# A change to a kernel

A Trainium2 kernel in raw Bass. Each change is traced through the code before it is run; then its result is given, and at the end why.

## The inputs

From the reference program:

~~~python
kernel_name = 'mk_perceiver_d1_seqx_r4_7192e1'
~~~

The reference program's inputs, by name, type and shape:

~~~text
x: float32 [8, 64, 256]
ctx_1024: float32 [8, 1601, 256]
L0_xattn_Wq: float32 [256, 256]
L0_xattn_bq: float32 [256]
L0_xattn_Wk: float32 [256, 256]
L0_xattn_bk: float32 [256]
L0_xattn_Wv: float32 [256, 256]
L0_xattn_bv: float32 [256]
L0_xattn_Wo: float32 [256, 256]
L0_xattn_bo: float32 [256]
L0_attn_Wq: float32 [256, 256]
L0_attn_bq: float32 [256]
L0_attn_Wk: float32 [256, 256]
L0_attn_bk: float32 [256]
L0_attn_Wv: float32 [256, 256]
L0_attn_bv: float32 [256]
L0_ffn_centroids: float32 [8, 256]
L0_ffn_routing_bias: float32 [8]
L0_ffn_Wfc_r: float32 [8, 1024, 256]
L0_ffn_Wproj_r: float32 [8, 256, 1024]
L0_ffn_Wfc_sh: float32 [2, 1024, 256]
L0_ffn_Wproj_sh: float32 [2, 256, 1024]
~~~

## The kernel

This version passes the check below. Parts that the changes do not touch are left out, as marked.

~~~python
from contextlib import ExitStack
import concourse.bass as bass
from concourse import mybir
ALU = mybir.AluOpType
ACT = mybir.ActivationFunctionType
AX_X = mybir.AxisListType.X
F32 = mybir.dt.float32
F32R = mybir.dt.float32r
U32 = mybir.dt.uint32
P = 128
D = 256
C = D // P
B, SQ, KV = 8, 64, 1601
T = B // 2
N = B * SQ
F = 1024
J = F // P
SHARED, ROUTED, TOP = 2, 8, 2
KT = -(-KV // P)
KREM = KV - (KT - 1) * P
BANK = 512
SCH = -(-KV // BANK)
TG = -(-KT // 4)
STEP_W = C * P + D
EPS = 1e-5
SCALE = 1.0 / 16.0
MASKED = -3.0e38
OVER = (TOP * N - ROUTED) // P
SLOTS = ROUTED + OVER
RING = 4
LEAD = 3
HALF = N // 2
UNITS = 2 * SHARED * J
XWQT, XWKT, XWVT, XWO, AWQ, AWK, AWVT = range(7)
XBQ, XBK, XBV, ABQ, ABK, CENT = range(6)
NCOLS = CENT + ROUTED
EARLY_W = (5, 6, 3)
def scols(ch):
    return slice(ch * BANK, min(KV, (ch + 1) * BANK))
def plan():
    order = []
    for t in range(T - 1):
        c = t - 1
        chain = (lambda *names: [(name, c) for name in names]) if c >= 0 else (lambda *names: [])
        early = EARLY_W[t]
        order += [("T", t, 0), ("T", t, 1), *([("xn3T", c - 1)] if c >= 1 else []), ("T", t, 2), *chain("mixT"),
                  ("T", t, 3), *chain("proj", "norm2"), *([("W", t, 0, early)] if early else []),
                  ("S", t + 1, 0), *chain("xn2T"), ("S", t + 1, 1), *chain("tq"), ("S", t + 1, 2),
                  *chain("sc", "exp2"), ("S", t + 1, 3), *chain("v"), ("exp", t + 1, 0), ("exp", t + 1, 1),
                  ("W", t, early, early + 2), *chain("probT"), ("exp", t + 1, 2), ("exp", t + 1, 3),
                  ("W", t, early + 2, early + 4), *chain("z", "norm3"), ("W", t, early + 4, KT)]
    t, c = T - 1, T - 2
    order += [("T", t, 0), ("T", t, 1), ("xn3T", c - 1), ("T", t, 2), ("mixT", c), ("T", t, 3), ("proj", c),
              ("norm2", c), ("split", 0), ("W", t, 0, 3), ("split", 1), ("W", t, 3, 5), ("split", 2), ("xn2T", c),
              ("W", t, 5, 7), ("split", 3), ("tq", c), ("W", t, 7, 9), ("sc", c), ("exp2", c), ("split", 4),
              ("W", t, 9, 10), ("v", c), ("lead", 0), ("split", 5), ("W", t, 10, 11), ("lead", 1),
              ("W", t, 11, KT), ("split", 6), ("probT", c), ("lead", 2), ("split", 7), ("unit", 0),
              ("mixT", t), ("z", c), ("unit", 1),
              ("proj", t), ("norm3", c),
              ("unit", 2), ("norm2", t), ("split", 8), ("unit", 3), ("xn3T", c), ("xn2T", t),
              ("split", 9), ("unit", 4), ("tq", t), ("split", 10), ("unit", 5), ("sc", t), ("split", 11), ("unit", 6),
              ("exp2", t), ("v", t), ("unit", 7), ("split", 12), ("split", 13), ("probT", t), ("route", 0),
              ("unit", 8), ("split", 14), ("z", t), ("route", 1), ("unit", 9), ("norm3", t), ("split", 15),
              ("route", 2), ("unit", 10), ("xn3T", t), ("unit", 11), ("route", 3), ("sigmoid", ),
              ("top2", ), ("indices", ),
              ("unit", 12), ("hot", ), ("choices", ), ("unit", 13), ("unit", 14), ("unit", 15), ("rank", ),
              ("place", ), ("place_experts", ), ("unit", 16), ("place_rows", ), ("place_tokens", ),
              ("unit", 17), ("tables", ), ("unit", 18), ("gap", ), ("unit", 19), ("gates", ), ("unit", 20),
              ("unit", 21), ("unit", 22), ("unit", 23), ("shared_out", 0)]
    order += [("unit", 24), ("slot_down", 0), ("unit", 25), ("unit", 26), ("slot_down", 1), ("unit", 27),
              ("unit", 28), ("slot_rows", ), ("unit", 29), ("unit", 30), ("unit", 31), ("shared_out", 1)]
    return order
def build(nc, x_d, ctx_d, ctxT_d, squares_d, cols_d, rows_d, experts_d, out_d, slot_x_d, notes_d, results_d):
    with ExitStack() as whole:
        def sb(name, shape, dt=F32, stack=whole):
            return stack.enter_context(nc.sbuf_tensor(name, shape, dt))
        def sem(name):
            return whole.enter_context(nc.semaphore(name))
        ident = sb("ident", [P, P])
        mask = sb("mask", [P, P])
        neghalf = sb("neghalf", [P, T])
        tri = sb("tri", [P, P])
        ones = sb("ones", [P, P])
        iota8 = sb("iota8", [P, T, ROUTED])
        iota128 = sb("iota128", [P, ROUTED])
        over_no = sb("over_no", [P, OVER, ROUTED])
        zeros = sb("zeros", [P, D])
        cols = sb("cols", [P, C, NCOLS])
        rows = sb("rows", [P, 2 * D + ROUTED])
        vecs = sb("vecs", [P, 2 * C])
        xs = sb("xs", [P, T, D])
        xn = sb("xn", [P, T, D])
        xT = sb("xT", [P, C, N])
        xh = sb("xh", [P, C, N], F32R)
        xl = sb("xl", [P, C, N], F32R)
        cq = sb("cq", [P, T])
        stats = sb("stats", [P, T, 6])
        mv = sb("mv", [P, T, 2])
        veps = sb("veps", [P, T])
        rstd = sb("rstd", [P, T])
        cmax = sb("cmax", [P, SCH])
        small = sb("small", [P, 8])
        nb = sb("nb", [P, 1])
        lsum = sb("lsum", [P, 2, SCH])
        linv = sb("linv", [P, 2])
        c2 = sb("c2", [P, 1])
# ... lines 107 to 117 left out
        before = sb("before", [P, T, ROUTED])
# ... lines 119 to 123 left out
        after = sb("after", [P, OVER, ROUTED])
# ... lines 125 to 140 left out
        with ExitStack() as phase1:
            sb("room_for_expert0", [P, J, STEP_W], F32, phase1)
            ctx, ctxT = [None, None], [None, None]
            for i in range(2):
                ctx[i] = sb(f"ctx{i}", [P, 2, KT, D], F32, phase1)
                ctxT[i] = sb(f"ctxT{i}", [P, 2, C, KV], F32, phase1)
            squares = sb("squares", [P, 7, C, D + 1], F32, phase1)
            aq = sb("aq", [P, C, D], F32, phase1)
            wvo = sb("wvo", [P, C, D], F32, phase1)
# ... lines 150 to 163 left out
            sm = sb("sm", [P, P], F32, phase1)
        raw, whi, wlo = [None, None], [None, None], [None, None]
        with ExitStack() as shared_phase:
            raw[0] = sb("raw0", [P, J, STEP_W], F32, shared_phase)
            whi[0] = sb("whi0", [P, J, STEP_W], F32R, shared_phase)
            wlo[0] = sb("wlo0", [P, J, STEP_W], F32R, shared_phase)
            raw[1] = sb("raw1", [P, J, STEP_W], F32, shared_phase)
            whi[1] = sb("whi1", [P, J, STEP_W], F32R, shared_phase)
            wlo[1] = sb("wlo1", [P, J, STEP_W], F32R, shared_phase)
# ... lines 173 to 186 left out
        dhi[0] = sb("dhi0", [P, J, D], F32R)
        dlo[0] = sb("dlo0", [P, J, D], F32R)
        xrowT = sb("xrowT", [P, C, P])
        psum = whole.enter_context(nc.psum_tensor("psum", [P, 8 * BANK], F32))
        def bank(b, lo=0, n=BANK):
            return psum[:, b * BANK + lo:b * BANK + lo + n]
        PT = 4
        PO = 6
        CHAIN = 7
        def chain_bank(t):
            return CHAIN if t < T - 1 else PT + 1
        x_in, query_squares_in, squares_in, cols_in, rows_in = (
            sem("x_in"), sem("query_squares_in"), sem("squares_in"), sem("cols_in"), sem("rows_in"))
        ctx_in = [sem("ctx0_in"), sem("ctx1_in")]
        ctxT_in = [[sem("ctxT0_start_in"), sem("ctxT0_rest_in")], [sem("ctxT1_start_in"), sem("ctxT1_rest_in")]]
        raw_in = [sem("raw0_in"), sem("raw1_in")]
        ring_in = [sem(f"ring{b}_in") for b in range(RING)]
        xrow_in, notes_in = [sem(f"xrow{b}_in") for b in range(RING)], sem("notes_in")
        consts = sem("consts")
        pool_own, dve_own = sem("pool_own"), sem("dve_own")
        bcast_ready = sem("bcast_ready")
        fold_ps, fold_act, fold_dve = sem("fold_ps"), sem("fold_act"), sem("fold_dve")
        var_ready, rstd_ready = sem("var_ready"), sem("rstd_ready")
        xn1_ready, xT_ps, xT_sb, q_ps, q_sb = (
            sem("xn1_ready"), sem("xT_ps"), sem("xT_sb"), sem("q_ps"), sem("q_sb"))
        scores_ps, nb_ready, exp_done = sem("scores_ps"), sem("nb_ready"), sem("exp_done")
        probT_ps, probT_act, probT_dve = sem("probT_ps"), sem("probT_act"), sem("probT_dve")
        pv_ps, mix_ready, mixT_ps, mixT_sb = sem("pv_ps"), sem("mix_ready"), sem("mixT_ps"), sem("mixT_sb")
        proj_ps, x1_ready, xn2_ready, xn2T_ps, xn2T_sb = (
            sem("proj_ps"), sem("x1_ready"), sem("xn2_ready"), sem("xn2T_ps"), sem("xn2T_sb"))
        tq_ps, tq_sb, c2_sb = sem("tq_ps"), sem("tq_sb"), sem("c2_sb")
        sc2_ps, sm_ready, nb2_ready, prob2_ready = (
            sem("sc2_ps"), sem("sm_ready"), sem("nb2_ready"), sem("prob2_ready"))
        v_ps, v_sb, prob2T_ps, prob2T_sb = sem("v_ps"), sem("v_sb"), sem("prob2T_ps"), sem("prob2T_sb")
        z_ps, x2_ready, xn3_ready, xn3T_ps, xn3T_sb = (
            sem("z_ps"), sem("x2_ready"), sem("xn3_ready"), sem("xn3T_ps"), sem("xn3T_sb"))
        xh_ready, xl_ready = sem("xh_ready"), sem("xl_ready")
        route_ps, rz_ready, sig_ready, gap_ready, tanh_done = (
            sem("route_ps"), sem("rz_ready"), sem("sig_ready"), sem("gap_ready"), sem("tanh_done"))
        chosen_ready, rank_ps, expert_ready, rows_of_ready = (
            sem("chosen_ready"), sem("rank_ps"), sem("expert_ready"), sem("rows_of_ready"))
        slots_zeroed, notes_blank, scattered, notes_ready, noted = (
            sem("slots_zeroed"), sem("notes_blank"), sem("scattered"), sem("notes_ready"), sem("noted"))
        whi_ready, wlo_ready = sem("whi_ready"), sem("wlo_ready")
        hidden_ps, gelu_done, hhi_ready, hlo_ready = (
            sem("hidden_ps"), sem("gelu_done"), sem("hhi_ready"), sem("hlo_ready"))
        down_ps, shared_read = sem("down_ps"), sem("shared_read")
        xrowT_ps, xrowT_sb, slot_hidden_ps, slot_gelu = (
            sem("xrowT_ps"), sem("xrowT_sb"), sem("slot_hidden_ps"), sem("slot_gelu"))
        slot_down_ps, result_row_ready, y_rows_ready, y_rows_out = (
            sem("slot_down_ps"), sem("result_row_ready"), sem("y_rows_ready"), sem("y_rows_out"))
        slot_hhi_ready, slot_hlo_ready, dhi_ready, dlo_ready = (
            sem("slot_hhi_ready"), sem("slot_hlo_ready"), sem("dhi_ready"), sem("dlo_ready"))
        picked_in = [sem(f"picked{t}_in") for t in range(T)]
        y_ready, y_out = sem("y_ready"), sem("y_out")
        H_BANKS = (0, 1, 4)
        SHARED_BANK = 2
        SLOT_OUT_BANKS, SLOT_X_BANK = (4, 6), 5
        ROUTE_BANK, RANK_BANK = 6, 7
        ORDER = plan()
        NORMS = {item: 2 + n for n, item in enumerate(item for item in ORDER if item[0] in ("proj", "z"))}
        def unit_at(n):
            return (n // J) % SHARED, n % J, n // (SHARED * J)
        block = whole.enter_context(nc.Block())
        @block.sync
        def _(sp):
            sp.dma_start(xs[:, :, :], x_d.rearrange("(t p) d -> p t d", p=P)).then_inc(x_in, 16)
            sp.dma_start(squares[:, 0:2], squares_d[:, 0:2]).then_inc(query_squares_in, 16)
            sp.dma_start(cols[:, :, :], cols_d.rearrange("(c p) n -> p c n", p=P)).then_inc(cols_in, 16)
            for t in range(T):
                if t >= 2:
                    sp.wait_ge(scores_ps, SCH * (t - 1))
                for half, s in enumerate((slice(0, 2 * BANK), slice(2 * BANK, KV))):
                    sp.dma_start(ctxT[t % 2][:, :, :, s],
                                 ctxT_d[2 * t:2 * t + 2, :, s].rearrange("b (c p) k -> p b c k", p=P)
                                 ).then_inc(ctxT_in[t % 2][half], 16)
                if t == 0:
                    sp.dma_start(squares[:, 2:7], squares_d[:, 2:7]).then_inc(squares_in, 16)
                    sp.dma_start(rows[:, :], rows_d.partition_broadcast(P)).then_inc(rows_in, 16)
                if t >= 2:
                    sp.wait_ge(pv_ps, t - 1)
                for b in range(2):
                    sp.dma_start(ctx[t % 2][:, b, 0:KT - 1, :],
                                 ctx_d[2 * t + b, 0:(KT - 1) * P].rearrange("(k p) d -> p k d", p=P)
                                 ).then_inc(ctx_in[t % 2], 16)
                    sp.dma_start(ctx[t % 2][0:KREM, b, KT - 1, :],
                                 ctx_d[2 * t + b, (KT - 1) * P:KV]).then_inc(ctx_in[t % 2], 16)
            sp.wait_ge(consts, 7)
            sp.dma_start(slot_x_d.rearrange("(s p) d -> p s d", p=P),
                         zeros[:, :].unsqueeze(1).to_broadcast([P, SLOTS, D])).then_inc(slots_zeroed, 16)
            sp.dma_start(notes_d.rearrange("(s p) n -> p s n", p=P), blank_notes[:, :, :]).then_inc(notes_blank, 16)
            sp.dma_start(raw[0][:, :, :], experts_d[0]).then_inc(raw_in[0], 16)
            sp.wait_ge(pv_ps, T - 1)
            sp.wait_ge(scores_ps, SCH * (T - 1))
            sp.dma_start(raw[1][:, :, :], experts_d[1]).then_inc(raw_in[1], 16)
            def load(b, expert):
                sp.dma_start(ring[b][:, :, :], experts_d[bass.ds(expert + SHARED, 1)].rearrange("e p j w -> p (e j) w")
                             ).then_inc(ring_in[b], 16)
            sp.wait_ge(pv_ps, T)
            load(2, 2)
            load(3, 3)
            sp.wait_ge(wlo_ready, J)
            load(0, 0)
            sp.wait_ge(wlo_ready, 2 * J)
            load(1, 1)
            slots_x = slot_x_d.rearrange("(s p) d -> p s d", p=P)
            def load_rows(b, slot):
                sp.dma_start(xrow[:, b, :], slots_x[:, bass.ds(slot, 1), :].rearrange("p s d -> p (s d)")
                             ).then_inc(xrow_in[b], 16)
            sp.wait_ge(scattered, 16 * TOP * T)
            sp.wait_ge(down_ps, UNITS - J)
            for b in range(RING):
                load_rows(b, b)
            sp.wait_ge(noted, 16 * TOP * T)
            sp.dma_start(slot_notes[:, :, :], notes_d.rearrange("(s p) n -> p s n", p=P)).then_inc(notes_in, 16)
            sp.wait_ge(expert_ready, 1)
            def feed(b, slot):
                expert = sp.value_load(expert_of[0:1, bass.ds(slot, 1)], min_val=0, max_val=ROUTED - 1)
                sp.wait_ge(xrowT_ps, slot - RING + 1)
                load_rows(b, slot)
                sp.wait_ge(slot_hidden_ps, 2 * (slot - RING) + 2)
                sp.wait_ge(dlo_ready, 2 * (slot - RING) + 2)
                load(b, expert)
            with sp.Fori(1, SLOTS // RING) as turn:
                for b in range(RING):
                    feed(b, turn * RING + b)
            for b in range(SLOTS % RING):
                feed(b, SLOTS - SLOTS % RING + b)
            sp.wait_ge(y_rows_out, 16 * SLOTS)
            results = results_d[0:TOP * N].rearrange("(k t p) d -> p k t d", k=TOP, p=P)
            for t in range(T):
                sp.dma_start(picked[:, :, t, :], results[:, :, t, :]).then_inc(picked_in[t], 16)
            for t in range(T):
                sp.wait_ge(y_ready, t + 1)
                sp.dma_start(out_d[t * P:(t + 1) * P, :], xs[:, t, :]).then_inc(y_out, 16)
            sp.wait_ge(y_out, 16 * T)
        @block.gpsimd
        def _(pool):
            own = [0]
            def link(ins):
                own[0] += 1
                ins.then_inc(pool_own, 1)
                pool.wait_ge(pool_own, own[0])
            pool.memset(neghalf[:, :], -0.5).then_inc(consts, 1)
            link(pool.memset(ident[:, :], 0.0))
            pool.affine_select(out=ident[:, :], in_=ident[:, :], compare_op=ALU.not_equal, fill=1.0, base=0,
                               pattern=[[-1, P]], channel_multiplier=1).then_inc(consts, 1)
            pool.memset(ones[:, :], 1.0).then_inc(consts, 1)
            link(pool.memset(mask[:, :], 0.0))
            link(pool.affine_select(out=mask[:, :], in_=mask[:, :], compare_op=ALU.is_ge, fill=MASKED, base=0,
                                    pattern=[[-1, P]], channel_multiplier=1))
            pool.memset(mask[SQ:P, 0:SQ], MASKED).then_inc(consts, 1)
            pool.wait_ge(consts, 4)
            link(pool.memset(tri[:, :], 1.0))
            pool.affine_select(out=tri[:, :], in_=tri[:, :], compare_op=ALU.is_ge, fill=0.0, base=-1,
                               pattern=[[1, P]], channel_multiplier=-1).then_inc(consts, 1)
            pool.memset(zeros[:, :], 0.0).then_inc(consts, 1)
            pool.wait_ge(consts, 6)
            link(pool.iota(iota128[:, :], pattern=[[P, ROUTED]], base=0, channel_multiplier=0,
                           allow_small_or_imprecise_dtypes=True))
            link(pool.iota(over_no[:, :, :], pattern=[[1, OVER], [0, ROUTED]], base=0, channel_multiplier=0,
# ... lines 348 to 370 left out
            pool.wait_ge(rows_of_ready, 1)
            for k in range(TOP):
                for t in range(T):
                    pool.indirect_dma_start(out=slot_x_d,
                                            out_offset=bass.IndirectOffsetOnAxis(ap=rows_of[:, k, t:t + 1], axis=0),
                                            in_=xn[:, t, :], in_offset=None).then_inc(scattered, 16)
            pool.wait_ge(notes_blank, 16)
            pool.wait_ge(notes_ready, 1)
            for k in range(TOP):
                for t in range(T):
                    pool.indirect_dma_start(out=notes_d,
                                            out_offset=bass.IndirectOffsetOnAxis(ap=rows_of[:, k, t:t + 1], axis=0),
                                            in_=notes[:, k, t, :], in_offset=None).then_inc(noted, 16)
            pool.wait_ge(notes_in, 16)
            pool.tensor_copy(result_row[:, :], slot_notes[:, :, 0]).then_inc(result_row_ready, 1)
            pool.wait_ge(result_row_ready, 1)
            for slot in range(SLOTS):
                pool.wait_ge(y_rows_ready, slot + 3)
                pool.indirect_dma_start(out=results_d,
                                        out_offset=bass.IndirectOffsetOnAxis(ap=result_row[:, slot:slot + 1], axis=0),
                                        in_=y_rows[:, slot, :], in_offset=None).then_inc(y_rows_out, 16)
        @block.tensor
        def _(pe):
            def mm(out, lhsT, rhs, first, last):
                return pe.matmul(out, lhsT, rhs, start=first, stop=last)
            def fold(b, left, right):
                for m in range(C):
                    for k in range(C):
                        ins = mm(bank(b, m * D, D), squares[:, left, k, m * P:(m + 1) * P],
                                 squares[:, right, k, 0:D], k == 0, k == C - 1)
                ins.then_inc(fold_ps, 1)
            def fold_vec(b, at, left, col):
                for m in range(C):
                    for k in range(C):
                        ins = mm(bank(b, at + m, 1), squares[:, left, k, m * P:(m + 1) * P],
                                 cols[:, k, col:col + 1], k == 0, k == C - 1)
                return ins
            def fold_row(b, spread, right):
                for k in range(C):
                    ins = mm(bank(b, 0, D + 1), bcast[:, spread, k, :], squares[:, right, k, :], k == 0, k == C - 1)
                return ins
            pe.wait_ge(query_squares_in, 16)
            fold(0, XWQT, XWKT)
            pe.wait_ge(cols_in, 16)
            fold_vec(1, D + 1, XWKT, XBQ)
            pe.wait_ge(bcast_ready, 1)
            fold_row(1, 0, XWQT).then_inc(fold_ps, 1)
            pe.wait_ge(consts, 7)
            pe.wait_ge(xn1_ready, T)
            for t in range(T):
                for c in range(C):
                    ins = pe.transpose(bank(PT + t // 2, (t % 2) * D + c * P, P),
                                       xn[:, t, c * P:(c + 1) * P], ident[:, :])
                if t % 2 == 1:
                    ins.then_inc(xT_ps, 1)
            pe.wait_ge(fold_act, 1)
            for t in range(T):
                pe.wait_ge(xT_sb, t // 2 + 1)
                tok = slice(t * P, (t + 1) * P)
                for m in range(C):
                    for k in range(C):
                        ins = mm(bank(PO + t // 2, (t % 2) * D + m * P, P), aq[:, k, m * P:(m + 1) * P],
                                 xT[:, k, tok], k == 0, k == C - 1)
                if t % 2 == 1:
                    ins.then_inc(q_ps, 1)
            def scores(t, ch):
                if t == 0 and ch == 0:
                    pe.wait_ge(q_sb, 2)
                    pe.wait_ge(fold_dve, 1)
                if ch % 2 == 0:
                    pe.wait_ge(ctxT_in[t % 2][ch // 2], 16 * (t // 2 + 1))
                if t >= 1:
                    pe.wait_ge(exp_done, SCH * (t - 1) + ch + 1)
                s = scols(ch)
                for c in range(C):
                    for b in range(2):
                        ins = mm(psum[b * SQ:(b + 1) * SQ, s], qT[:, c, t * P + b * SQ:t * P + (b + 1) * SQ],
                                 ctxT[t % 2][:, b, c, s], c == 0, c == C - 1)
                ins.then_inc(scores_ps, 1)
            def transpose_probs(t, g):
                if g == 0:
                    pe.wait_ge(exp_done, SCH * (t + 1))
                if g == 0 and t >= 1:
                    pe.wait_ge(probT_act, 3 * t - 1)
                elif g == 1 and t >= 1:
                    pe.wait_ge(probT_act, 3 * t)
                elif g == 2:
                    pe.wait_ge(probT_act, 3 * t + 1)
                elif g == 3:
                    pe.wait_ge(probT_dve, t + 1)
                for k in range(4 * g, min(4 * g + 4, KT)):
                    r = P if k < KT - 1 else KREM
                    ins = pe.transpose(bank(PT + g % 2, (k % 4) * P, P)[0:r, :],
                                       prob[:, k * P:k * P + r], ident[:, :])
                ins.then_inc(probT_ps, 1)
            def weigh(t, k0, k1):
                if k0 == 0:
                    pe.wait_ge(ctx_in[t % 2], 64 * (t // 2 + 1))
                    pe.wait_ge(probT_act, 3 * (t + 1))
                    pe.wait_ge(probT_dve, t + 1)
                    if t >= 1:
                        pe.wait_ge(mix_ready, t)
                for k in range(k0, k1):
                    r = P if k < KT - 1 else KREM
                    for b in range(2):
                        ins = mm(bank(PO, 0, D)[b * SQ:(b + 1) * SQ, :], probT[0:r, k, b * SQ:(b + 1) * SQ],
                                 ctx[t % 2][0:r, b, k, :], k == 0, k == KT - 1)
                if k1 == KT:
                    ins.then_inc(pv_ps, 1)
            def chain_mixT(t):
                pe.wait_ge(mix_ready, t + 1)
                if 1 <= t < T - 1:
                    pe.wait_ge(xn3T_sb, t)
                for c in range(C):
                    ins = pe.transpose(bank(chain_bank(t), c * P, P), mix[:, c * P:(c + 1) * P], ident[:, :])
                ins.then_inc(mixT_ps, 1)
            def chain_proj(t):
                pe.wait_ge(mixT_sb, t + 1)
                if t == 0:
                    pe.wait_ge(fold_act, 2)
                for c in range(C):
                    ins = mm(bank(chain_bank(t), 0, D), mixT[:, c, :], wvo[:, c, :], c == 0, c == C - 1)
                ins.then_inc(proj_ps, 1)
            def chain_xn2T(t):
                pe.wait_ge(xn2_ready, t + 1)
                for c in range(C):
                    ins = pe.transpose(bank(chain_bank(t), c * P, P), xn[:, t, c * P:(c + 1) * P], ident[:, :])
                ins.then_inc(xn2T_ps, 1)
            def chain_tq(t):
                pe.wait_ge(xn2T_sb, t + 1)
                if t == 0:
                    pe.wait_ge(fold_act, 3)
                for m in range(C):
                    for k in range(C):
                        ins = mm(bank(chain_bank(t), m * P, P), a2[:, k, m * P:(m + 1) * P], xn2T[:, k, :],
                           k == 0, k == C - 1)
                ins.then_inc(tq_ps, 1)
            def chain_scores(t):
                pe.wait_ge(tq_sb, C * (t + 1))
                for c in range(C):
                    ins = mm(bank(chain_bank(t), 0, P), tq[:, c, :], xn2T[:, c, :], c == 0, c == C - 1)
                ins.then_inc(sc2_ps, 1)
            def chain_v(t):
                pe.wait_ge(sm_ready, t + 1)
                for c in range(C):
                    ins = mm(bank(chain_bank(t), 0, D), xn2T[:, c, :], squares[:, AWVT, c, 0:D], c == 0, c == C - 1)
                ins.then_inc(v_ps, 1)
            def chain_prob2T(t):
                pe.wait_ge(prob2_ready, t + 1)
                pe.wait_ge(v_sb, t + 1)
                pe.transpose(bank(chain_bank(t), 0, P), prob2[:, :], ident[:, :]).then_inc(prob2T_ps, 1)
            def chain_z(t):
                pe.wait_ge(prob2T_sb, t + 1)
                mm(bank(chain_bank(t), 0, D), prob2T[:, :], v2[:, :], True, True).then_inc(z_ps, 1)
            def chain_xn3T(t):
                pe.wait_ge(xn3_ready, t + 1)
                for c in range(C):
                    ins = pe.transpose(bank(chain_bank(t), c * P, P), xn[:, t, c * P:(c + 1) * P], ident[:, :])
                ins.then_inc(xn3T_ps, 1)
            for ch in range(SCH):
                scores(0, ch)
            pe.wait_ge(squares_in, 16)
            for m in range(C):
                for k in range(C):
                    ins = mm(bank(PT, m * D, D), squares[:, XWVT, k, m * P:(m + 1) * P],
                             squares[:, XWO, k, 0:D], k == 0, k == C - 1)
            ins.then_inc(fold_ps, 1)
            for m in range(C):
                for k in range(C):
                    ins = mm(bank(PT + 1, m * D, D), squares[:, AWQ, k, m * P:(m + 1) * P],
                             squares[:, AWK, k, 0:D], k == 0, k == C - 1)
            ins.then_inc(fold_ps, 1)
            for k in range(C):
                mm(bank(PO, 0, D), bcast[:, 1, k, :], squares[:, XWO, k, 0:D], k == 0, k == C - 1)
            fold_vec(PO, D, AWK, ABQ)
            pe.wait_ge(bcast_ready, 3)
            fold_row(CHAIN, 2, AWQ).then_inc(fold_ps, 1)
            pe.wait_ge(fold_act, 3)
            pe.wait_ge(fold_dve, 4)
            def route(t):
                pe.wait_ge(xn3T_sb, t + 1)
                for c in range(C):
                    ins = mm(bank(ROUTE_BANK, t * ROUTED, ROUTED), xT[:, c, t * P:(t + 1) * P],
                             cols[:, c, CENT:CENT + ROUTED], c == 0, c == C - 1)
                ins.then_inc(route_ps, 1)
            def ranks():
                pe.wait_ge(chosen_ready, 1)
                mm(bank(RANK_BANK, 0, T * ROUTED), tri[:, :], chosen[:, :, :].rearrange("p t e -> p (t e)"),
                   True, False)
                mm(bank(RANK_BANK, 0, T * ROUTED), ones[:, :], before[:, :, :].rearrange("p t e -> p (t e)"),
                   False, True)
                mm(bank(RANK_BANK, T * ROUTED, ROUTED), ones[:, :], total[:, :], True, True).then_inc(rank_ps, 1)
            def hidden(n, tok):
                w, j, _ = unit_at(n)
                h = bank(H_BANKS[n % LEAD], 0, tok.stop - tok.start)
                parts = ((whi, xh), (whi, xl), (wlo, xh))
                for c in range(C):
                    for p, (wp, xp) in enumerate(parts):
                        ins = mm(h, wp[w][:, j, c * P:(c + 1) * P], xp[:, c, tok],
                                 c == 0 and p == 0, c == C - 1 and p == len(parts) - 1)
                ins.then_inc(hidden_ps, 1)
            def unit_down(n):
                e, j, half = unit_at(n)
                for p, (hp, wp) in enumerate(((hhi, whi), (hhi, wlo), (hlo, whi))):
                    if hp is hhi:
                        pe.wait_ge(hhi_ready, n + 1)
                    else:
                        pe.wait_ge(hlo_ready, n + 1)
                    for tile in range(2):
                        first = (e, j, p, tile) == (0, 0, 0, 0)
                        last = (e, j, p) == (SHARED - 1, J - 1, 2)
                        ins = pe.matmul(bank(SHARED_BANK + half, tile * D, D),
                                        hp[:, n % LEAD, tile * P:(tile + 1) * P], wp[e][:, j, C * P:STEP_W],
                                        start=first, stop=last, skip_group_check=True)
                ins.then_inc(down_ps, 1)
            def unit_hidden(n):
                if n >= LEAD:
                    pe.wait_ge(gelu_done, n - LEAD + 1)
                e, j, half = unit_at(n)
                pe.wait_ge(xl_ready, 2 * (half + 1))
                pe.wait_ge(wlo_ready, J * e + j + 1)
                hidden(n, slice(half * HALF, (half + 1) * HALF))
            def unit(n):
                unit_down(n)
                if n + LEAD < UNITS:
                    unit_hidden(n + LEAD)
            def slot_rows(b, n):
                pe.wait_ge(xrow_in[b], 16 * n)
                for c in range(C):
                    ins = pe.transpose(bank(SLOT_X_BANK, c * P, P), xrow[:, b, c * P:(c + 1) * P], ident[:, :])
                ins.then_inc(xrowT_ps, 1)
            mine = {"T": transpose_probs, "S": scores, "W": weigh, "mixT": chain_mixT, "proj": chain_proj,
                    "xn2T": chain_xn2T, "tq": chain_tq, "sc": chain_scores, "v": chain_v,
                    "probT": chain_prob2T, "z": chain_z, "xn3T": chain_xn3T, "lead": unit_hidden,
                    "unit": unit, "route": route, "rank": ranks, "slot_rows": lambda: slot_rows(0, 1)}
            for what, *args in ORDER:
                if what in mine:
                    mine[what](*args)
            def slot_hidden(b, half):
                for j in range(4 * half, 4 * half + 4):
                    for c in range(C):
                        ins = mm(bank(H_BANKS[half], (j % 4) * P, P), ring[b][:, j, c * P:(c + 1) * P],
                                 xrowT[:, c, :], c == 0, c == C - 1)
                ins.then_inc(slot_hidden_ps, 1)
            def slot_start(slot, b, n):
                pe.wait_ge(ring_in[b], 16 * n)
                pe.wait_ge(xrowT_sb, slot + 1)
                slot_hidden(b, 0)
# ... lines 619 to 648 left out
        def _(act):
            act.wait_ge(fold_ps, 1)
            act.activation(aq[:, :, :].rearrange("p c d -> p (c d)"), bank(0), ACT.Copy, scale=SCALE
                           ).then_inc(fold_act, 1)
            for h in range(2):
                act.wait_ge(xT_ps, h + 1)
                act.activation(xT[:, :, 2 * h * P:2 * (h + 1) * P].rearrange("p c (t n) -> p t c n", t=2),
                               bank(PT + h).rearrange("p (t c n) -> p t c n", t=2, c=C), ACT.Copy
                               ).then_inc(xT_sb, 1)
            act.wait_ge(fold_dve, 1)
            for h in range(2):
                act.wait_ge(q_ps, h + 1)
                for c in range(C):
                    ins = act.activation(qT[:, c, 2 * h * P:2 * (h + 1) * P].rearrange("p (t n) -> p t n", t=2),
                                         bank(PO + h).rearrange("p (t c n) -> p t c n", t=2, c=C)[:, :, c, :],
                                         ACT.Identity, bias=vecs[:, c:c + 1])
                ins.then_inc(q_sb, 1)
            def exps(t, ch):
                act.wait_ge(nb_ready, t + 1)
                s = scols(ch)
                act.activation(prob[:, s], psum[:, s], ACT.Exp, bias=nb[:, :], accum_out=lsum[:, t % 2, ch:ch + 1]
                               ).then_inc(exp_done, 1)
            def probT_copy(t, g):
# ... lines 672 to 680 left out
            def xn2T_copy(t):
                act.wait_ge(xn2T_ps, t + 1)
                act.activation(xn2T[:, :, :].rearrange("p c n -> p (c n)"), bank(chain_bank(t), 0, D), ACT.Copy
                               ).then_inc(xn2T_sb, 1)
            def tq_copy(t):
                act.wait_ge(tq_ps, t + 1)
                for c in range(C):
                    act.activation(tq[:, c, :], bank(chain_bank(t), c * P, P), ACT.Identity,
                                   bias=vecs[:, C + c:C + c + 1]).then_inc(tq_sb, 1)
            def exp2(t):
                act.wait_ge(nb2_ready, t + 1)
                act.activation(prob2[:, :], sm[:, :], ACT.Exp, bias=nb2[:, :], accum_out=lsum2[:, :]
                               ).then_inc(prob2_ready, 1)
            def prob2T_copy(t):
                act.wait_ge(prob2T_ps, t + 1)
                act.activation(prob2T[:, :], bank(chain_bank(t), 0, P), ACT.Copy).then_inc(prob2T_sb, 1)
            def xn3T_copy(t):
                tok = slice(t * P, (t + 1) * P)
                act.wait_ge(xn3T_ps, t + 1)
                act.activation(xT[:, :, tok], bank(chain_bank(t), 0, D).rearrange("p (c n) -> p c n", c=C), ACT.Copy
                               ).then_inc(xn3T_sb, 1)
                act.wait_ge(xn3T_sb, t + 1)
                act.activation(xh[:, :, tok], xT[:, :, tok], ACT.Copy).then_inc(xh_ready, 1)
            def split_high(j, w):
                act.activation(whi[w][:, j, :], raw[w][:, j, :], ACT.Copy).then_inc(whi_ready, 1)
            def split(q):
                e, j = q // J, q % J
                if j == 0:
                    act.wait_ge(raw_in[e % 2], 16 * (e // 2 + 1))
                if q == 0:
                    act.wait_ge(pv_ps, T - 1)
                if q == J:
                    act.wait_ge(pv_ps, T)
                split_high(j, e % 2)
            def stage(n):
# ... lines 716 to 723 left out
            def unit(n):
                if n + LEAD < UNITS:
                    stage(n + LEAD)
            def route():
                act.wait_ge(rz_ready, 2)
                act.activation(sg[:, :, :, :].rearrange("p a t e -> p (a t e)"),
                               rz[:, :, :, :].rearrange("p a t e -> p (a t e)"), ACT.Exp, scale=-1.0
                               ).then_inc(sig_ready, 1)
            def gates():
                act.wait_ge(gap_ready, 1)
                act.activation(gap[:, :], gap[:, :], ACT.Tanh, scale=0.5).then_inc(tanh_done, 1)
            def split_down(b, half):
                steps = slice(4 * half, 4 * half + 4)
                act.activation(dhi[b % 2][:, steps, :], ring[b][:, steps, C * P:STEP_W], ACT.Copy
                               ).then_inc(dhi_ready, 1)
            def first_split_down(half):
                act.wait_ge(ring_in[0], 16)
                split_down(0, half)
            for ch in range(SCH):
                exps(0, ch)
            act.wait_ge(fold_ps, 3)
            act.activation(wvo[:, :, :].rearrange("p c d -> p (c d)"), bank(PT), ACT.Copy).then_inc(fold_act, 1)
            act.wait_ge(fold_ps, 4)
            act.activation(a2[:, :, :].rearrange("p c d -> p (c d)"), bank(PT + 1), ACT.Copy, scale=SCALE
                           ).then_inc(fold_act, 1)
            mine = {"T": probT_copy, "exp": exps, "xn2T": xn2T_copy, "tq": tq_copy, "exp2": exp2,
                    "probT": prob2T_copy, "xn3T": xn3T_copy, "split": split, "unit": unit,
# ... lines 751 to 755 left out
            def slot_features(slot, half):
                act.wait_ge(slot_hidden_ps, 2 * slot + half + 1)
                act.activation(slot_h[:, half, :], bank(H_BANKS[half]), ACT.Gelu).then_inc(slot_gelu, 1)
                act.wait_ge(slot_gelu, 2 * slot + half + 1)
                act.activation(slot_hhi[:, half, :], slot_h[:, half, :], ACT.Copy).then_inc(slot_hhi_ready, 1)
# ... lines 761 to 776 left out
        def _(dve):
            own = [0]
            def link(ins):
                own[0] += 1
                ins.then_inc(dve_own, 1)
                dve.wait_ge(dve_own, own[0])
            def stats_of(t):
                link(dve.bn_stats(stats[:, t, :], xs[:, t, :]))
                link(dve.bn_aggr(mv[:, t, :], stats[:, t, :]))
                dve.tensor_scalar(veps[:, t:t + 1], mv[:, t, 1:2], EPS, None, ALU.add).then_inc(var_ready, 1)
            def norm(t, ready):
                dve.wait_ge(rstd_ready, ready)
                return dve.tensor_scalar(xn[:, t, :], xs[:, t, :], mv[:, t, 0:1], rstd[:, t:t + 1],
                                         ALU.subtract, ALU.mult)
            def q_dot_bk(out, t, attention):
                return dve.tensor_tensor_reduce(product[:, :], xn[:, t, :], wrow[:, attention, 0:D], 1.0,
                                                wrow[:, attention, D:D + 1], ALU.mult, ALU.add, out)
# ... lines 794 to 812 left out
            dve.tensor_scalar(wrow[:, 0, :], bank(1, 0, D + 1), SCALE, None, ALU.mult)
            dve.tensor_scalar(vecs[:, 0:C], bank(1, D + 1, C), SCALE, None, ALU.mult).then_inc(fold_dve, 1)
            dve.wait_ge(fold_dve, 1)
            for t in range(T):
                link(q_dot_bk(cq[:, t:t + 1], t, 0))
            def max_chunk(t, ch):
                dve.wait_ge(scores_ps, SCH * t + ch + 1)
                ins = dve.tensor_reduce(cmax[:, ch:ch + 1], psum[:, scols(ch)], AX_X, ALU.max)
                if ch == SCH - 1:
                    link(ins)
                    link(dve.tensor_reduce(small[:, 0:1], cmax[:, :], AX_X, ALU.max))
                    link(dve.tensor_tensor(small[:, 1:2], small[:, 0:1], cq[:, t:t + 1], ALU.add))
                    if t >= 1:
                        dve.wait_ge(exp_done, SCH * t)
                    dve.tensor_tensor(nb[:, :], cq[:, t:t + 1], small[:, 1:2], ALU.subtract).then_inc(nb_ready, 1)
            for ch in range(SCH):
                max_chunk(0, ch)
            dve.wait_ge(fold_ps, 5)
            dve.wait_ge(rows_in, 16)
            dve.tensor_tensor(mix[:, :], bank(PO, 0, D), rows[:, 0:D], ALU.add).then_inc(fold_dve, 1)
            dve.tensor_scalar(vecs[:, C:2 * C], bank(PO, D, C), SCALE, None, ALU.mult).then_inc(fold_dve, 1)
            dve.tensor_scalar(wrow[:, 1, :], bank(CHAIN, 0, D + 1), SCALE, None, ALU.mult).then_inc(fold_dve, 1)
            dve.wait_ge(fold_dve, 2)
            for t in range(T):
                ins = dve.tensor_tensor(xs[:, t, :], xs[:, t, :], mix[:, :], ALU.add)
            link(ins)
            def probT_copy(t, g):
                if g == 1:
                    dve.wait_ge(probT_ps, TG * t + g + 1)
                    dve.tensor_copy(probT[:, 4 * g:4 * g + 4, :].rearrange("p k n -> p (k n)"),
                                    bank(PT + g % 2)).then_inc(probT_dve, 1)
            def mix_scale(t):
                dve.wait_ge(exp_done, SCH * (t + 1))
                link(dve.tensor_reduce(small[:, 2:3], lsum[:, t % 2, :], AX_X, ALU.add))
                link(dve.reciprocal(linv[:, 0:1], small[:, 2:3]))
                dve.wait_ge(pv_ps, t + 1)
                dve.tensor_scalar(mix[:, :], bank(PO, 0, D), linv[:, 0:1], None, ALU.mult).then_inc(mix_ready, 1)
            def mixT_copy(t):
                dve.wait_ge(mixT_ps, t + 1)
                dve.tensor_copy(mixT[:, :, :].rearrange("p c n -> p (c n)"), bank(chain_bank(t), 0, D)
                                ).then_inc(mixT_sb, 1)
            def x1_add(t):
                dve.wait_ge(proj_ps, t + 1)
                dve.tensor_tensor(xs[:, t, :], bank(chain_bank(t), 0, D), xs[:, t, :], ALU.add).then_inc(x1_ready, 1)
            def norm2(t):
                norm(t, NORMS["proj", t]).then_inc(xn2_ready, 1)
            def c2_dot(t):
                dve.wait_ge(xn2_ready, t + 1)
                dve.wait_ge(fold_dve, 4)
                q_dot_bk(c2[:, :], t, 1).then_inc(c2_sb, 1)
            def softmax2(t):
# ... lines 864 to 870 left out
            def v_copy(t):
                dve.wait_ge(v_ps, t + 1)
                dve.tensor_tensor(v2[:, :], bank(chain_bank(t), 0, D), rows[:, D:2 * D], ALU.add).then_inc(v_sb, 1)
# ... lines 874 to 881 left out
            def norm3(t):
                norm(t, NORMS["z", t]).then_inc(xn3_ready, 1)
                dve.wait_ge(xn3_ready, t + 1)
                link(dve.tensor_tensor(xs[:, t, :], xs[:, t, :], xn[:, t, :], ALU.add))
            def split_x(t):
                tok = slice(t * P, (t + 1) * P)
                dve.wait_ge(xh_ready, t + 1)
                dve.tensor_tensor(xl[:, :, tok], xT[:, :, tok], xh[:, :, tok].bitcast(F32), ALU.subtract
                                  ).then_inc(xl_ready, 1)
            def x1_stats(t):
                x1_add(t)
                dve.wait_ge(x1_ready, t + 1)
                stats_of(t)
            def weigh(t, k0, k1):
                if k1 == KT:
                    mix_scale(t)
            def split_low(q, j, w):
                dve.wait_ge(whi_ready, q + 1)
                dve.tensor_tensor(wlo[w][:, j, :], raw[w][:, j, :], whi[w][:, j, :].bitcast(F32), ALU.subtract
                                  ).then_inc(wlo_ready, 1)
            def stage(n):
                dve.wait_ge(hhi_ready, n + 1)
                dve.tensor_tensor(hlo[:, n % LEAD, :], hraw[:, n % LEAD, :], hhi[:, n % LEAD, :].bitcast(F32),
                                  ALU.subtract).then_inc(hlo_ready, 1)
            def unit(n):
                if n + LEAD < UNITS:
                    stage(n + LEAD)
            def route():
                dve.wait_ge(route_ps, T)
                z = bank(ROUTE_BANK, 0, T * ROUTED).rearrange("p (t e) -> p t e", t=T)
                dve.tensor_copy(rz[:, 0, :, :], z).then_inc(rz_ready, 1)
                dve.tensor_tensor(rz[:, 1, :, :], z,
                                  rows[:, 2 * D:2 * D + ROUTED].unsqueeze(1).to_broadcast([P, T, ROUTED]),
                                  ALU.add).then_inc(rz_ready, 1)
            def top2():
                dve.wait_ge(sig_ready, 1)
                sgf = sg[:, :, :, :].rearrange("p a t e -> p (a t e)")
                link(dve.tensor_scalar(sgf, sgf, 1.0, None, ALU.add))
                link(dve.reciprocal(sgf, sgf))
            def indices():
                for t in range(T):
                    ins = dve.max(top8[:, t, :], sg[:, 1, t, :])
                link(ins)
                for t in range(T):
                    ins = dve.max_index(idx8[:, t, :], top8[:, t, :], sg[:, 1, t, :])
                link(ins)
            def mark():
                link(dve.tensor_copy(idxf[:, :, :], idx8[:, :, 0:TOP]))
                for k in range(TOP):
                    ins = dve.tensor_tensor(hot[:, k, :, :], iota8[:, :, :],
                                            idxf[:, :, k:k + 1].to_broadcast([P, T, ROUTED]), ALU.is_equal)
                link(ins)
            def choices():
                link(dve.tensor_tensor(chosen[:, :, :], hot[:, 0, :, :], hot[:, 1, :, :], ALU.add))
                for t in range(1, T):
                    link(dve.tensor_tensor(before[:, t, :], before[:, t - 1, :], chosen[:, t - 1, :], ALU.add))
                dve.tensor_tensor(total[:, :], before[:, T - 1, :], chosen[:, T - 1, :], ALU.add
                                  ).then_inc(chosen_ready, 1)
# ... lines 940 to 947 left out
            def place_experts():
                link(dve.tensor_tensor_scan(over[:, 1, :], ones8[:, :], over[:, 0, :], 0.0, ALU.mult, ALU.add))
                link(dve.tensor_tensor(over[:, 2, :], over[:, 1, :], over[:, 0, :], ALU.subtract))
                link(dve.tensor_scalar(base[:, 0, :], over[:, 2, :], ROUTED - 1.0, float(P), ALU.add, ALU.mult))
                link(dve.tensor_tensor(base[:, 1, :], iota128[:, :], base[:, 0, :], ALU.subtract))
            def place_rows():
                link(dve.tensor_scalar(first[:, :, :], rank[:, :, :], P - 0.5, None, ALU.is_lt))
                link(dve.tensor_tensor(first[:, :, :], first[:, :, :],
                                       base[:, 1, :].unsqueeze(1).to_broadcast([P, T, ROUTED]), ALU.mult))
                link(dve.tensor_tensor(row[:, :, :], rank[:, :, :],
                                       base[:, 0, :].unsqueeze(1).to_broadcast([P, T, ROUTED]), ALU.add))
                link(dve.tensor_tensor(row[:, :, :], row[:, :, :], first[:, :, :], ALU.add))
            def place_tokens():
                for k in range(TOP):
                    ins = dve.tensor_tensor(gat[:, k, :, :], hot[:, k, :, :], row[:, :, :], ALU.mult)
                link(ins)
                link(dve.tensor_reduce(rows_of_f[:, :, :], gat[:, :, :, :], AX_X, ALU.add))
                dve.tensor_copy(rows_of[:, :, :], rows_of_f[:, :, :]).then_inc(rows_of_ready, 1)
            def tables():
                link(dve.tensor_tensor(after[:, :, :], over[:, 1, :].unsqueeze(1).to_broadcast([P, OVER, ROUTED]),
                                       over_no[:, :, :], ALU.is_le))
                link(dve.tensor_reduce(expert_f[:, ROUTED:SLOTS], after[:, :, :], AX_X, ALU.add))
                link(dve.tensor_scalar(expert_f[:, ROUTED:SLOTS], expert_f[:, ROUTED:SLOTS], ROUTED - 1.0, None,
                                       ALU.min))
                dve.tensor_copy(expert_of[:, :], expert_f[:, :]).then_inc(expert_ready, 1)
            def gap_of():
                dve.wait_ge(rows_of_ready, 1)
                for k in range(TOP):
                    ins = dve.tensor_tensor(gat[:, k, :, :], hot[:, k, :, :], sg[:, 0, :, :], ALU.mult)
                link(ins)
                link(dve.tensor_reduce(g2[:, :, :], gat[:, :, :, :], AX_X, ALU.add))
                dve.tensor_tensor(gap[:, :], g2[:, 0, :], g2[:, 1, :], ALU.subtract).then_inc(gap_ready, 1)
            def gates():
                dve.wait_ge(tanh_done, 1)
                for k in range(TOP):
                    ins = dve.tensor_scalar(notes[:, k, :, 1], gap[:, :], 0.5 - k, 0.5, ALU.mult, ALU.add)
                ins.then_inc(notes_ready, 1)
            def shared_out(half):
                dve.wait_ge(down_ps, SHARED * J * (half + 1))
                flat = xs[:, 2 * half:2 * half + 2, :].rearrange("p t d -> p (t d)")
                dve.tensor_tensor(flat, bank(SHARED_BANK + half), flat, ALU.add).then_inc(shared_read, 1)
            def rows_copy(n):
                dve.wait_ge(xrowT_ps, n)
                dve.tensor_copy(xrowT[:, :, :].rearrange("p c n -> p (c n)"), bank(SLOT_X_BANK, 0, D)
                                ).then_inc(xrowT_sb, 1)
            def split_down(slot, b, half):
                steps = slice(4 * half, 4 * half + 4)
                dve.wait_ge(dhi_ready, 2 * slot + half + 1)
                dve.tensor_tensor(dlo[b % 2][:, steps, :], ring[b][:, steps, C * P:STEP_W],
                                  dhi[b % 2][:, steps, :].bitcast(F32), ALU.subtract).then_inc(dlo_ready, 1)
# ... lines 998 to 1009 left out
            def low_features(slot, half):
                dve.wait_ge(slot_hhi_ready, 2 * slot + half + 1)
                dve.tensor_tensor(slot_hlo[:, half, :], slot_h[:, half, :], slot_hhi[:, half, :].bitcast(F32),
                                  ALU.subtract).then_inc(slot_hlo_ready, 1)
# ... lines 1014 to 1044 left out
def kernel(**inputs):
# ... lines 1046 to 1050 left out
    def up(w):
        return w.reshape(-1, J, P, C, P).transpose(0, 4, 1, 3, 2).reshape(-1, P, J, C * P)
    def down(w):
        return w.reshape(-1, D, J, P).transpose(0, 3, 2, 1)
    squares = np.stack([a["L0_xattn_Wq"].T, a["L0_xattn_Wk"].T, a["L0_xattn_Wv"].T, a["L0_xattn_Wo"],
                        a["L0_attn_Wq"], a["L0_attn_Wk"], a["L0_attn_Wv"].T])
    beside = np.stack([a["L0_xattn_bq"], a["L0_xattn_bk"], a["L0_xattn_bv"], a["L0_xattn_bo"],
                       a["L0_attn_bq"], a["L0_attn_bk"], a["L0_attn_bv"]])
    squares = np.concatenate([squares, beside[:, :, None]], axis=2)
    arrays = {
        "x_in_dram": a["x"].reshape(N, D),
        "ctx_dram": a["ctx_1024"],
        "ctxT_dram": a["ctx_1024"].transpose(0, 2, 1),
        "squares_dram": squares.reshape(7, C, P, D + 1).transpose(2, 0, 1, 3),
        "cols_dram": np.concatenate([np.stack([a["L0_xattn_bq"], a["L0_xattn_bk"], a["L0_xattn_bv"],
                                               a["L0_attn_bq"], a["L0_attn_bk"]]),
# ... lines 1067 to 1074 left out
    args = [nc.dram_tensor(k, v.shape, mb.dt.from_np(v.dtype), kind="ExternalInput").ap() for k, v in arrays.items()]
    out = nc.dram_tensor("out_dram", (N, D), mb.dt.float32, kind="ExternalOutput").ap()
    slot_x = nc.dram_tensor("slot_x_dram", (SLOTS * P, D), mb.dt.float32, kind="Internal").ap()
    notes = nc.dram_tensor("notes_dram", (SLOTS * P, 2), mb.dt.float32, kind="Internal").ap()
    results = nc.dram_tensor("results_dram", (TOP * N + SLOTS * P, D), mb.dt.float32, kind="Internal").ap()
# ... lines 1080 to 1083 left out
~~~

## The check

Each version is built for the chip and then run in the instruction-level simulator with its race detector on. The run must end, and the outputs must be finite and agree with the reference within bounds. A version can fail by a data race, a semaphore race, a deadlock, NaN or inf, wrong values, a read of memory that it has not written, or a refusal by the build. The simulator fills memory that was never written with NaN and refuses most reads of bytes that still belong to an earlier tile. The race detector takes semaphore waits and drains, with what follows from them, as order. Queue order serves between TensorE's matmuls and transposes, except in the row-tile case below; on another engine it does not order a compute instruction's write after an earlier compute instruction's read, whatever the distance. It also counts as data races, when nothing orders them, two engines on one PSUM bank and 32-partition quadrant, reads included; two matmuls from different row tiles of one tiling mode into one bank and quadrant; and two Pool instructions in which different Q7 cores both read or both write the same 16 partitions, the cores being counted from each operand's start partition. A wait on an engine's compute instruction covers its earlier compute instructions. Most reads of SBUF or PSUM bytes last written under another tensor's name are refused, padding included.

## Change 1, to the kernel above

~~~diff
--- before.py
+++ after.py
@@ -34,7 +34,7 @@
 XWQT, XWKT, XWVT, XWO, AWQ, AWK, AWVT = range(7)
 XBQ, XBK, XBV, ABQ, ABK, CENT = range(6)
 NCOLS = CENT + ROUTED
-EARLY_W = (5, 6, 3)
+EARLY_W = (5, 5, 4)
 def scols(ch):
     return slice(ch * BANK, min(KV, (ch + 1) * BANK))
 def plan():
@@ -250,8 +250,8 @@
         block = whole.enter_context(nc.Block())
         @block.sync
         def _(sp):
+            sp.dma_start(squares[:, 0:2], squares_d[:, 0:2]).then_inc(query_squares_in, 16)
             sp.dma_start(xs[:, :, :], x_d.rearrange("(t p) d -> p t d", p=P)).then_inc(x_in, 16)
-            sp.dma_start(squares[:, 0:2], squares_d[:, 0:2]).then_inc(query_squares_in, 16)
             sp.dma_start(cols[:, :, :], cols_d.rearrange("(c p) n -> p c n", p=P)).then_inc(cols_in, 16)
             for t in range(T):
                 if t >= 2:
@@ -271,14 +271,14 @@
                                  ).then_inc(ctx_in[t % 2], 16)
                     sp.dma_start(ctx[t % 2][0:KREM, b, KT - 1, :],
                                  ctx_d[2 * t + b, (KT - 1) * P:KV]).then_inc(ctx_in[t % 2], 16)
+            sp.dma_start(raw[0][:, :, :], experts_d[0]).then_inc(raw_in[0], 16)
+            sp.wait_ge(pv_ps, T - 1)
+            sp.wait_ge(scores_ps, SCH * (T - 1))
+            sp.dma_start(raw[1][:, :, :], experts_d[1]).then_inc(raw_in[1], 16)
             sp.wait_ge(consts, 7)
             sp.dma_start(slot_x_d.rearrange("(s p) d -> p s d", p=P),
                          zeros[:, :].unsqueeze(1).to_broadcast([P, SLOTS, D])).then_inc(slots_zeroed, 16)
             sp.dma_start(notes_d.rearrange("(s p) n -> p s n", p=P), blank_notes[:, :, :]).then_inc(notes_blank, 16)
-            sp.dma_start(raw[0][:, :, :], experts_d[0]).then_inc(raw_in[0], 16)
-            sp.wait_ge(pv_ps, T - 1)
-            sp.wait_ge(scores_ps, SCH * (T - 1))
-            sp.dma_start(raw[1][:, :, :], experts_d[1]).then_inc(raw_in[1], 16)
             def load(b, expert):
                 sp.dma_start(ring[b][:, :, :], experts_d[bass.ds(expert + SHARED, 1)].rearrange("e p j w -> p (e j) w")
                              ).then_inc(ring_in[b], 16)
@@ -434,8 +434,10 @@
                 if t % 2 == 1:
                     ins.then_inc(q_ps, 1)
             def scores(t, ch):
+                if t % 2 == 0 and ch == 0:
+                    pe.wait_ge(q_sb, t // 2 + 1)
                 if t == 0 and ch == 0:
-                    pe.wait_ge(q_sb, 2)
+                    pe.wait_ge(fold_act, 1)
                     pe.wait_ge(fold_dve, 1)
                 if ch % 2 == 0:
                     pe.wait_ge(ctxT_in[t % 2][ch // 2], 16 * (t // 2 + 1))
@@ -466,6 +468,8 @@
             def weigh(t, k0, k1):
                 if k0 == 0:
                     pe.wait_ge(ctx_in[t % 2], 64 * (t // 2 + 1))
+                    if t == 0:
+                        pe.wait_ge(fold_dve, 4)
                     pe.wait_ge(probT_act, 3 * (t + 1))
                     pe.wait_ge(probT_dve, t + 1)
                     if t >= 1:
@@ -540,13 +544,13 @@
                     ins = mm(bank(PT + 1, m * D, D), squares[:, AWQ, k, m * P:(m + 1) * P],
                              squares[:, AWK, k, 0:D], k == 0, k == C - 1)
             ins.then_inc(fold_ps, 1)
+            pe.wait_ge(q_sb, 2)
             for k in range(C):
                 mm(bank(PO, 0, D), bcast[:, 1, k, :], squares[:, XWO, k, 0:D], k == 0, k == C - 1)
             fold_vec(PO, D, AWK, ABQ)
             pe.wait_ge(bcast_ready, 3)
             fold_row(CHAIN, 2, AWQ).then_inc(fold_ps, 1)
             pe.wait_ge(fold_act, 3)
-            pe.wait_ge(fold_dve, 4)
             def route(t):
                 pe.wait_ge(xn3T_sb, t + 1)
                 for c in range(C):
~~~

### Trace

1. The diff, in order.
 - `EARLY_W` goes from (5, 6, 3) to (5, 5, 4), moving the cuts of PE's `weigh` and their `W` items.
 - SP issues the `squares[:, 0:2]` load before `xs` (`query_squares_in`, `x_in`).
 - SP issues the `raw[0]` and `raw[1]` loads, with the waits on `pv_ps` and `scores_ps`, before `consts` 7 and the DRAM blanking of `slot_x_d` and `notes_d`.
 - `scores` waits `q_sb` 1 at t=0 and 2 at t=2, plus `fold_act` 1 at t=0.
 - `weigh(0, 0, ..)` gains `fold_dve` 4.
 - `q_sb` 2 is added before the writes to bank 6, and `fold_dve` 4 is removed before the main order.

2. `EARLY_W`: KT = 13. For t=0 the pieces are 0-5, 5-7, 7-9, 9-13. For t=1 they are the same. For t=2 they are 0-4, 4-6, 6-8, 8-13. Each covers 0..12 once. Start is k==0 and stop is k==12, and `if k1 == KT` fires once per t, for `pv_ps` and for the DVE `mix_scale`. Item positions are unchanged, and no early value is 0. Closed.

3. Load order: the two DMAs have separate semaphores and destinations, and each consumer waits for its own full 16. Closed.

4. Does the earlier `raw[0]` load hit live bytes? `raw0` is the first tensor of its stack, as `room_for_expert0` was, both [128, 8, 512] fp32 = 16 KiB, and no printed line accesses the room. `consts` 7 guards pool constants held in `whole`. Closed for overlap.

5. `raw[1]`: 16 KiB each for raw0, whi0 and wlo0 put it at 48-64 KiB of the phase. ctx0 takes 26 KiB from 16 KiB, so ctxT0 spans 42 to about 67 KiB. Its last reader is `scores(2, ..)`, covered by `scores_ps` 12. Both waits moved along with the DMA.

6. Does the later blanking cause a cycle or a late scatter? SP now waits `pv_ps` 3 and `scores_ps` 12 first. PE reaches these through ctx and ctxT loads already issued. Before the change, SP passed `pv_ps` 2 (t=3) ahead of the blanking, so nothing at startup could depend on it. Pool waits `notes_blank` 16 before scattering notes. The `slots_zeroed` wait lies in lines left out (348 to 370), but the semaphore and its count are unchanged. `rows_of_ready` comes far later than `pv_ps` 3. The blanking reads `zeros`, which is in `whole`, after `consts` 7. The old code did not hold `raw[1]` behind completion of the `blank_notes` DMA, so the swap removes no completion order between them.

7. `scores(0, 0)` with `q_sb` 1: ACT's h=0 writes `qT[:, c, 0:256]`, which is t = 0 and 1, and increments on the last c. t=2 waits `q_sb` 2 before reading columns 256 up; t=3 follows on the same queue. Counts fit.

8. What else did the old `q_sb` 2 at t=0 order? Scores write banks 0-3. Bank 0 was read by ACT for `aq`; `fold_act` 1 closes it. Bank 1 was read by DVE for `wrow` and `vecs`; `fold_dve` 1 is on the later of the two and covers the earlier one. ACT's second q copy reads bank 7 meanwhile, a different bank from 0-3.

9. The folds after the first scores: bank 4 gets XWVT·XWO and bank 5 gets AWQ·AWK. ACT read these for xT; PE waited `xT_sb` 2 in its q loop at t=2. Bank 6 and CHAIN bank 7 were read by ACT as `bank(PO + h)`. The new `pe.wait_ge(q_sb, 2)` stands before both writes. Closed. ACT reaches the fold copies after its q copies in program order, so no wait cycle arises.

10. DVE could now run `max_chunk(0, ..)` while ACT does q copy h=1. DVE writes `cmax`, `small` and `nb`; ACT reads `vecs[:, 0:C]` and bank 7. The later DVE write `vecs[:, C:2 * C]` is disjoint and follows `fold_ps` 5, itself after `q_sb` 2.

11. Removed `fold_dve` 4: it protected DVE reads of bank 6 (`mix`, `vecs`) and bank 7 (`wrow`). Before the first weigh, PE runs T(0, 0..3), writing banks 4 and 5 only; their ACT readers are covered by `fold_act` 3. W(0, 0, 5) is the first write to bank 6, with k0 == 0 and t == 0, so it waits `fold_dve` 4. Bank 7 is next written by `mixT` of chain 0 in the t=1 round, behind that wait on the same queue.

12. Can that wait hang? DVE increments `fold_dve` 2, 3 and 4 after `fold_ps` 5 and `rows_in`, both supplied earlier, and before its `probT_copy(0, 1)`. T(0, 3) already needs `probT_dve` 1. No cycle. ACT's `tq` read of `vecs[:, C:]` follows `tq_ps`, which is still behind the wait.

13. Nothing found fails. The riskiest new access is the bank 6/7 fold after scores began on `q_sb` 1; it is closed by the added `pe.wait_ge(q_sb, 2)`. Next is bank 6 in the first weigh, closed by `pe.wait_ge(fold_dve, 4)`. The residue is Pool's unprinted lines around `slots_zeroed`. The forecast is a pass.

Verdict before the run: it passes the check (chance of passing: 93 in 100).

### Result

The version passed the check.

## Why change 1 passed

A near version failed with a data race:

~~~text
PsumBankConflict: PSUM bank conflict (core 0): PE WRITE(psum) and the earlier Activation READ(psum) both use PSUM bank 7, partitions 0-31, and nothing orders them: the earlier instruction is Activation instruction #7 and engine PE is only synchronized with Activation instructions through #5.
Prior Instruction I-1972 : ACT Activation out=[dt.float32@qT_set+768:[[1024, 128], [1, 256]]] in=[dt.float32@psum_set+3712:[[4096, 128], [256, 2], [1, 128]], dt.float32@vecs_set+1:[[4, 128], [1, 1]], 1, 0] func=ActivationFunctionType.Identity  update:S[q_sb]++1
[cut]
~~~

From that version to this one:

~~~diff
--- before.py
+++ after.py
@@ -35,5 +35,5 @@
 XBQ, XBK, XBV, ABQ, ABK, CENT = range(6)
 NCOLS = CENT + ROUTED
-EARLY_W = (4, 5, 4)
+EARLY_W = (5, 5, 4)
 def scols(ch):
     return slice(ch * BANK, min(KV, (ch + 1) * BANK))
@@ -545,4 +545,5 @@
                              squares[:, AWK, k, 0:D], k == 0, k == C - 1)
             ins.then_inc(fold_ps, 1)
+            pe.wait_ge(q_sb, 2)
             for k in range(C):
                 mm(bank(PO, 0, D), bcast[:, 1, k, :], squares[:, XWO, k, 0:D], k == 0, k == C - 1)
~~~

The easiest place to break was PSUM bank 7. ACT's q copies read `bank(PO + h)`: bank 6 for h=0, bank 7 for h=1. The first increments `q_sb` to 1, the second to 2. Change 1 lets `scores(0, 0)` start at `q_sb` 1, so PE can run on to `fold_row(CHAIN, 2, AWQ)`, which writes bank 7, while the h=1 copy still reads it. The added `pe.wait_ge(q_sb, 2)` precedes that write. In the starting kernel, `pe.wait_ge(q_sb, 2)` at the head of `scores` did this.

The near version lacked that line. Its message fits by count: ACT instructions #1 to #3 are `aq` and two `xT` copies, #4 and #5 the h=0 q copies, #6 and #7 the h=1 ones. PE was synchronized through #5, which is `q_sb` 1. Psum offset 3712 is 7*512+128, bank 7. The PE write is not printed; likely it is that `fold_row`. Bank 6 was already covered by #5.

The rule is the check's: two engines on one bank and quadrant need an order, reads included. The PSUM page of the Trainium skill makes it a hardware error too. The `EARLY_W` difference bears on neither read nor write.

The removed `fold_dve` 4 wait is replaced in `weigh(0, 0, 5)`, the first later write to bank 6.

The trace in hindsight. The forecast was right. Step 9 decided it: it put ACT's reads of banks 6 and 7 before the fold writes and closed them with `pe.wait_ge(q_sb, 2)`. Steps 11 and 12 closed the moved `fold_dve` 4 wait. Step 13 groups banks 6 and 7, of which only bank 7 depended on the new wait. Step 6 leaned on left-out Pool lines for the wait on `slots_zeroed`. The pass settles that doubt for the simulator; a chip run is not run.

To carry over. When a wait is weakened from a later count to an earlier one, list every PSUM bank whose reader only the later count covered, and find the new wait ahead of the next TensorE write to each.
